# A change to a kernel

A Trainium2 kernel in raw Bass. Each change is traced through the code before it is run; then its result is given, and at the end why.

## The inputs

From the reference program:

~~~python
kernel_name = 'mk_vit_tower_cls_d2_tok_img2048_r4_7a0588'
~~~

The reference program's inputs, by name, type and shape:

~~~text
x: float32 [16, 128, 64, 2]
cls_tok: float32 [1, 1, 512]
L0_tok_log_dt: float32 [128, 2]
L0_tok_Lambda: float32 [64, 2]
L0_attn_W_in: float32 [512, 64]
L0_attn_W_fwd: float32 [64, 128]
L0_attn_W_bwd: float32 [64, 128]
L0_attn_W_out: float32 [128, 512]
L0_attn_gamma: float32 [512]
L0_attn_beta: float32 [512]
L0_ffn_gate_w: float32 [8, 512]
L0_ffn_w_gate: float32 [8, 256, 512]
L0_ffn_w_up: float32 [8, 256, 512]
L0_ffn_w_down: float32 [8, 512, 256]
L0_ffn_sh_gate: float32 [512, 512]
L0_ffn_sh_up: float32 [512, 512]
L0_ffn_sh_down: float32 [512, 512]
L0_ffn_se_gate_w: float32 [1, 512]
L1_attn_Wq: float32 [32, 512]
L1_attn_Wk: float32 [32, 512]
L1_attn_Wog: float32 [512, 512]
L1_attn_Wig: float32 [512, 512]
L1_attn_g_weight: float32 [512]
L1_ffn_gate_w: float32 [8, 512]
L1_ffn_w_gate: float32 [8, 512, 352]
L1_ffn_w_up: float32 [8, 512, 352]
L1_ffn_w_down: float32 [8, 352, 512]
L1_ffn_sw_gate: float32 [512, 1408]
L1_ffn_sw_up: float32 [512, 1408]
L1_ffn_sw_down: float32 [1408, 512]
L1_ffn_shared_gate_w: float32 [512, 1]
~~~

## The kernel

This version passes the check below. Parts that the changes do not touch are left out, as marked.

~~~python
from contextlib import ExitStack
import concourse.bass as bass
import numpy as np
from concourse import mybir
F32 = mybir.dt.float32
F32R = mybir.dt.float32r
I32 = mybir.dt.int32
U32 = mybir.dt.uint32
ALU = mybir.AluOpType
ACT = mybir.ActivationFunctionType
AX = mybir.AxisListType
P = 128
NB = 16
NH = 128
NS = 64
L = 512
D = 512
KD = D // P
T = NB + 1
NCOL = NB * NH
NTOK = NB * (NH + 1)
SEQ = NH + 1
NQ = 4
QC = 512
LN_EPS = 1e-5
SILU_SCALE = 32 ** -0.5
TB = 8
TI, TJ = 8, 64
# ... lines 29 to 33 left out
class Chain:
    def __init__(self, eng, sem, base=0):
        self.eng, self.sem, self.base, self.n = eng, sem, base, 0
    def put(self, ins):
        self.n += 1
        ins.then_inc(self.sem, 1)
    def wait(self):
        self.eng.wait_ge(self.sem, self.base + self.n)
    def link(self, ins):
        self.put(ins)
        self.wait()
# ... lines 45 to 49 left out
def is_first(i):
    return isinstance(i, int) and i == 0
def bc(ap, dim, n):
    shape = list(ap.shape)
    shape[dim] = n
    return ap.to_broadcast(shape)
class Arena:
    def __init__(self, tensor, at=0, origin=0):
        self.tensor, self.at, self.origin = tensor, at, origin
    def take(self, *shape, rows=P, dt=F32):
        size = int(np.prod(shape))
        flat = self.tensor[0:rows, self.at - self.origin:self.at - self.origin + size]
        self.at += size + size % 2
        assert self.at - self.origin <= self.tensor.shape[1], self.at
        if dt != F32:
            flat = flat.bitcast(dt)
        if len(shape) == 1:
            return flat
        names = [f"d{k}" for k in range(len(shape))]
        return flat.rearrange(f"p ({' '.join(names)}) -> p {' '.join(names)}",
                              **{n: s for n, s in zip(names[1:], shape[1:])})
def tokenizer(nc, sem, sb, ps, d, h0, hb, h_in):
    a = Arena(sb)
    HH, NG = NH // 2, 3
# ... lines 74 to 151 left out
    def vector(v):
        c = Chain(v, dch)
        v.wait_ge(par_in, 8 * 16)
        def exp_parts(x):
            X, N, R, PM, S, NI = x, en, er, ep, es, eni
# ... lines 157 to 168 left out
        c.link(v.scalar_tensor_tensor(out=dt, in0=ep, scalar=1.0, in1=es, op0=ALU.add, op1=ALU.mult))
# ... lines 170 to 175 left out
        c.link(v.scalar_tensor_tensor(out=ktf, in0=kc[:, 1, 0:NK], scalar=pos[:, 0:1], in1=kc[:, 0, 0:NK], op0=ALU.mult, op1=ALU.add))
# ... lines 177 to 184 left out
        c.link(v.scalar_tensor_tensor(out=t0, in0=t0, scalar=-MAGIC, in1=p1, op0=ALU.add, op1=ALU.subtract))
        c.put(v.tensor_scalar(p1, t0, -1.0, None, ALU.mult))
        c.link(v.tensor_scalar(q, fb, V2, None, ALU.mult))
        c.put(v.scalar_tensor_tensor(out=q, in0=fa, scalar=V3, in1=q, op0=ALU.mult, op1=ALU.add))
        c.link(v.tensor_scalar(t0, fb, V1, None, ALU.mult))
        c.link(v.scalar_tensor_tensor(out=t0, in0=fa, scalar=V2, in1=t0, op0=ALU.mult, op1=ALU.add))
# ... lines 191 to 227 left out
        c.link(v.scalar_tensor_tensor(out=em, in0=es, scalar=-1.0, in1=em, op0=ALU.add, op1=ALU.add))
# ... lines 229 to 237 left out
        c.put(v.scalar_tensor_tensor(out=xr, in0=dr, scalar=lam[:, 0:1], in1=s0, op0=ALU.mult, op1=ALU.subtract))
        c.link(v.scalar_tensor_tensor(out=xi, in0=dr, scalar=lam[:, 1:2], in1=s1, op0=ALU.mult, op1=ALU.add))
        c.put(v.tensor_tensor(s0, xr, xr, ALU.mult))
        c.link(v.tensor_tensor(s1, xi, xi, ALU.mult))
        c.link(v.scalar_tensor_tensor(out=s0, in0=s0, scalar=1e-7, in1=s1, op0=ALU.add, op1=ALU.add))
# ... lines 243 to 254 left out
        c.link(v.scalar_tensor_tensor(out=ncai, in0=ncai, scalar=-1.0, in1=ncar, op0=ALU.mult, op1=ALU.subtract))
        v.tensor_tensor(ncar, tb, ta, ALU.subtract).then_inc(tabr, 1)
        v.wait_ge(w_in, 64)
        for k in range(NHC):
# ... lines 259 to 266 left out
            for b in range(2):
                h8 = slice(k * HC + b * H8, k * HC + (b + 1) * H8)
                o8 = slice(b * H8, (b + 1) * H8)
                part = ps[:, 4:6, :].rearrange("p b (h i c) -> p (b h) i c", i=TI, c=NB)
# ... lines 271 to 273 left out
                v.tensor_tensor(U4[:, o8], U4[:, o8], part, ALU.add).then_inc(ur, 1)
# ... lines 275 to 294 left out
    def scalar(s):
# ... lines 296 to 311 left out
        for k in range(NHC):
# ... lines 313 to 317 left out
            for b in range(2):
                s.wait_ge(prod, 2 * k + b + 1)
                s.activation(ob[:, u, b * QC:(b + 1) * QC], ps[:, 2 * u + b, :], ACT.Copy).then_inc(evac, 1)
    def tensor(t):
        for k in range(NHC):
            u = k % 2
            t.wait_ge(br, 3 * k + 3)
            for b in range(2):
# ... lines 326 to 328 left out
                for h in range(H8):
                    hh = H8 * b + h
                    o = ps[:, 2 * u + b, h * TJ:(h + 1) * TJ]
                    mm = t.matmul(o, ub[:, u, hh, :], bb[:, u, hh, :], start=True, stop=True)
                mm.then_inc(prod, 1)
# ... lines 334 to 345 left out
def early(t):
    return isinstance(t, int) and t < 2
class Norm:
# ... lines 349 to 357 left out
    def closed(self, c):
        self.count += c.n
# ... lines 360 to 376 left out
    def solve_some(self, v, c, tiles, eps=LN_EPS):
# ... lines 378 to 408 left out
def scan_layer(nc, sem, sb, ps, d, h_in, g, at):
    a = Arena(sb, at)
    hb, xn, xnT, yb, ident, norm = g.h, g.xn, g.xnT, g.y, g.ident, g.norm
# ... lines 412 to 415 left out
    F = (lambda x: x.rearrange("p b s -> p (b s)"))
# ... lines 417 to 449 left out
    def vector(v):
        v.wait_ge(h_in[0], 32)
        norm.clear(v)
        c = norm.chain(v)
        for tiles in GROUPS:
            for t in tiles:
                if t % NQ == 0:
                    v.wait_ge(h_in[t // NQ], 16 if t == NB else 32)
                norm.take_stats(v, hb, t)
                c.n += 1
            norm.solve_some(v, c, tiles)
            for t in tiles:
                norm.apply(v, xn, hb, t).then_inc(xr, 1)
# ... lines 463 to 477 left out
        def y_stats(n):
            r = tile_rows(n)
            v.wait_ge(outp, YORDER.index(n) + 1)
            c.put(v.bn_stats(norm.stats[0:r, n, :], ps[0:r, y_bank(n), :]))
            stats_at[n] = c.base + c.n
        def y_mean(n):
            r = tile_rows(n)
            v.wait_ge(norm.sem, stats_at[n])
            c.put(v.bn_aggr(norm.mv[0:r, n, :], norm.stats[0:r, n, :]))
            aggr_at[n] = c.base + c.n
        def y_gamma(n):
            r = tile_rows(n)
            y = ps[0:r, y_bank(n), :]
            v.wait_ge(norm.sem, aggr_at[n])
            v.scalar_tensor_tensor(out=y if n in own else yb[0:r, n, :], in0=y, scalar=norm.mv[0:r, n, 0:1], in1=gam[0:r], op0=ALU.subtract, op1=ALU.mult).then_inc(yr, 1)
# ... lines 493 to 500 left out
        norm.newton(v, c, norm.mv[:, :, 1], 1.0, LN_EPS)
        norm.closed(c)
        y_solved.append(norm.count)
        v.wait_ge(hbr, T)
        v.wait_ge(yr, T)
        def h_own(k):
            n = own[k]
            r = tile_rows(n)
            v.scalar_tensor_tensor(out=hb[0:r, n, :], in0=ps[0:r, y_bank(n), :], scalar=norm.rstd[0:r, n:n + 1], in1=hb[0:r, n, :], op0=ALU.mult, op1=ALU.add).then_inc(hr, 1)
        def own_stats(k):
            v.wait_ge(hr, k + 1)
            norm.take_stats(v, hb, own[k])
        def lent_stats(k):
            v.wait_ge(tch, k + 1)
            norm.take_stats(v, hb, lent[k])
# ... lines 516 to 519 left out
        for k in range(FREED):
            lent_stats(k)
            what, i = todo.pop(0)
            what(i)
        for what, i in todo:
            what(i)
    def gpsimd(p):
# ... lines 527 to 535 left out
        for k, n in enumerate(lent):
# ... lines 537 to 539 left out
    def scalar(s):
# ... lines 541 to 552 left out
        s.wait_ge(norm.sem, y_solved[0])
        for n in lent:
            r = tile_rows(n)
            s.activation(yb[0:r, n, :], yb[0:r, n, :], ACT.Copy, scale=norm.rstd[0:r, n:n + 1]).then_inc(ctr, 1)
    def tensor(t):
        t.wait_ge(w_in, 3 * 16)
        def project(cols, w, bank):
            for k in range(KD):
                mm = t.matmul(ps[:, bank, 0:w], win[:, k, :], xnT[:, k, cols], start=(k == 0), stop=(k == KD - 1))
            mm.then_inc(zp, 1)
        for n in range(T):
# ... lines 564 to 567 left out
            if n == 7:
                project(slice(0, QC), QC, 2)
        t.wait_ge(tev, T)
        for q in range(1, NQ):
            project(slice(q * QC, (q + 1) * QC), QC, 2 + q)
        project(slice(NCOL, NTOK), NB, 6)
        t.wait_ge(zr, NQ + 1)
        t.wait_ge(w_fb, 16 * 7)
        def gates(c, u):
            if not early(c):
# ... lines 578 to 584 left out
        for i, n in enumerate(YORDER):
# ... lines 586 to 591 left out
    def done(sp):
        sp.wait_ge(hr, KEPT)
        sp.wait_ge(tch, FREED)
    return sync, vector, gpsimd, scalar, tensor, done
NE = 8
NTILE = (2 * NTOK + NE * (P - 1)) // P
NSLOT = NTILE * P
# ... lines 599 to 604 stand in the diff
    hb, ident, norm = g.h, g.ident, g.norm
    xn = Arena(g.low).take(T, D)
    NF = -(-F // P)
    FR = [min(P, F - P * f) for f in range(NF)]
    GW, DW = KD * 2 * F, NF * D
    EW = GW + DW
    SGW = KD * 2 * SF
    ex = g.experts[:, 0:NE * EW].rearrange("p (e w) -> p e w", e=NE)
    exg, exd = (lambda e, k, j, w: ex[:, e, k * 2 * F + j:k * 2 * F + j + w]), (lambda e, f, r: ex[0:r, e, GW + f * D:GW + (f + 1) * D])
    r = Arena(g.rounded, g.y_at, g.y_at)
    xnL = r.take(KD, NTOK)
    wrh, wrl = r.take(KD, NE + 1), r.take(KD, NE + 1)
# ... lines 617 to 631 stand in the diff
    lg, oh0, oh1, t8, mm8 = (a.take(T, NE) for _ in range(5))
    sg, m1, m2, wt = a.take(T), a.take(T), a.take(T), a.take(2, T)
    iota, iot, valid = a.take(NE), a.take(NTILE), a.take(T)
    tri, ones = xg[:, 0, 0:P], xg[:, 0, P:2 * P]
    cnt, base, incl, one8 = (a.take(NE) for _ in range(4))
    cni = a.take(NE, dt=I32)
    slot_u, pos_u, tmp_u = a.take(2, T, dt=U32), a.take(2, T, dt=U32), a.take(T, dt=U32)
    tab, idx = a.take(T, 2, 2), a.take(NTILE, 2)
    tab_u, idx_u = tab.bitcast(U32), idx.bitcast(U32)
    cmp = Arena(g.high, w.at, g.high_at).take(NTILE * NE).rearrange("p (t e) -> p t e", e=NE)
    etab = a.take(NTILE)
    eti = a.take(NTILE, dt=I32)
    xd, slots, hd = dram["xn"], dram["slots"], dram["h"]
    xd_rows, hd_rows = by_sequence(xd), by_sequence(hd)
    xr, turned, tev = sem(name + "_xn_ready"), sem(name + "_turned"), sem(name + "_xnT_ready")
    r_in, rp, sgm = sem(name + "_router_loaded"), sem(name + "_scores_and_ranks"), sem(name + "_sigmoids")
    w_in, whr, wlr = sem(name + "_weights_loaded"), sem(name + "_weights_hi"), sem(name + "_weights_lo")
    wrr, xl, scp, scr = sem(name + "_router_split"), sem(name + "_xnT_lo_ready"), sem(name + "_scoresT"), sem(name + "_scoresT_ready")
    gu, silr, mulr = sem(name + "_gate_up"), sem(name + "_silu"), sem(name + "_hidden_raw")
# ... lines 651 to 657 stand in the diff
    tx, txr = sem(name + "_rows_turned"), sem(name + "_rowsT_ready")
    eg, esr, ehr = sem(name + "_e_gate_up"), sem(name + "_e_silu"), sem(name + "_e_hidden")
    th, thr = sem(name + "_e_hidden_turned"), sem(name + "_e_hiddenT_ready")
    ed, eyr = sem(name + "_e_down"), sem(name + "_e_out_ready")
    yst = [sem(f"{name}_e_out_stored{u}") for u in range(2)]
    hst = sem(name + "_h_stored")
    def load_block(sp, name2, dst_g, dst_d, b, s):
        sp.dma_start(dst_g, d[name2 + "_gate_up"][b].rearrange("p k f -> p (k f)")).then_inc(s, 16)
        full = NF if FR[-1] == P else NF - 1
        sp.dma_start(dst_d(slice(0, P), 0, full), d[name2 + "_down"][b, 0:full * P, :].rearrange("(f p) n -> p f n", p=P)).then_inc(s, 16)
        if full < NF:
            sp.dma_start(dst_d(slice(0, FR[-1]), full, NF), d[name2 + "_down"][b, full * P:F, :].unsqueeze(1)).then_inc(s, 16)
    def load_expert(sp, e, s):
        load_block(sp, name, ex[:, e, 0:GW], lambda r, f0, f1: ex[r, e, GW + f0 * D:GW + f1 * D].rearrange("p (f n) -> p f n", n=D), e, s)
    def sync(sp):
        before(sp)
        sp.dma_start(wr, d[name + "_router"]).then_inc(r_in, 16)
        for dst, src in ((iota, d["iota8"]), (iot, d["iota_tiles"])):
# ... lines 676 to 700 left out
        sp.dma_start(idx_u, slots.rearrange("(p t) o -> p t o", t=NTILE)).then_inc(ix, 16)
        def more(b):
            sp.wait_ge(wlr, b)
            sp.wait_ge(whr, b)
            shared(b)
        with sp.Fori(3, NSH) as b:
            more(b)
        sp.wait_ge(e_in[0], 2 * 16 * WD)
        sp.sem_inc(rt, 1)
        for q in range(NQ):
            sp.wait_ge(acc, (NSH - 1) * T + unit_rank(4 * q + 3) + 1)
            sp.dma_start(hd_rows[1:SEQ, 4 * q:4 * q + 4], hb[:, 4 * q:4 * q + 4, :]).then_inc(hst, 16)
        sp.wait_ge(acc, NSH * T)
        sp.dma_start(hd_rows[0], hb[0:NB, NB, :]).then_inc(hst, 16)
        sp.wait_ge(dn, NSH * T)
        for e in range(2, NE):
            load_expert(sp, e, e_in[e // 2])
        for k in range(1, NE // 2):
            sp.wait_ge(e_in[k], 2 * 16 * WD)
            sp.sem_inc(rt, 1)
    def stored(sp):
        for u in range(2):
            sp.wait_ge(yst[u], 16 * (NTILE // 2))
    def blocks(eng, body):
        pairs = (NSH - 2) // 2
# ... lines 726 to 728 left out
            body(2 * i + 2, 0)
        for b in range(2 * pairs + 1, NSH):
            body(b, b % 2)
    ACT_STEPS = [("silu", 0), ("silu", 1), ("hi", 0), ("hi", 1), ("silu", 2), ("hi", 2), ("split", 0),
                 ("silu", 3), ("hi", 3), ("silu", 4), ("hi", 4)]
    DVE_STEPS = [("early", 4), ("mul", 0), ("mul", 1), ("late", 4), ("lo", 0), ("lo", 1), ("early", 1), ("mul", 2), ("late", 1),
                 ("lo", 2), ("early", 2), ("split", 0), ("mul", 3), ("late", 2), ("lo", 3), ("early", 3), ("mul", 4), ("late", 3), ("lo", 4)]
# ... lines 736 to 756 stand in the diff
        return isinstance(b, int) and b == NSH - 1
    def vector(v):
        norm.solve(v)
        def lo(t, u):
            v.wait_ge(tev, t + 1)
            r = tile_rows(t)
            src = ps[:, u, 0:KD * r].rearrange("p (k n) -> p k n", k=KD)
            cols = slice(NCOL, NTOK) if r == NB else bass.ds(t * P, P)
            v.tensor_tensor(xnL[:, :, cols], src, xnT[:, :, cols], ALU.subtract).then_inc(xl, 1)
        def ready(t):
            norm.apply(v, xn, hb, t).then_inc(xr, 1)
        for t in range(3):
            ready(t)
        def quarter(q):
            for j in range(4):
                ready(4 * q + j + 3)
                lo(4 * q + j, j)
            if is_first(q):
                v.wait_ge(r_in, 7 * 16)
                v.wait_ge(wrr, 1)
                v.tensor_tensor(wrl, wr, wrh, ALU.subtract).then_inc(wrr, 1)
        looped(v, NQ - 1, quarter)
        ready(NB - 1)
        lo(NB - 4, 0)
        ready(NB)
        for j in range(1, 5):
            lo(NB - 4 + j, j % 4)
        def split(b, u):
            v.wait_ge(whr, b + 1)
            v.tensor_tensor(whl[:, u, 1], wraw, whl[:, u, 0], ALU.subtract).then_inc(wlr, 1)
        split(0, 0)
        c = norm.chain(v)
        c.link(v.memset(lg, 0.0))
        c.put(v.memset(sg, 0.0))
        v.wait_ge(rp, T)
        s3 = ps[:, 3, 0:T * 16].rearrange("p (t e) -> p t e", e=16)
        c.put(v.tensor_copy(lg[:, 0:NB, :], s3[:, 0:NB, 0:NE]))
        c.put(v.tensor_copy(lg[0:NB, NB, :], s3[0:NB, NB, 0:NE]))
        c.wait()
        c.put(v.tensor_copy(sg[:, 0:NB], s3[:, 0:NB, NE]))
        c.link(v.tensor_copy(sg[0:NB, NB:T], s3[0:NB, NB, NE:NE + 1]))
        io = bc(iota.unsqueeze(1), 1, T)
        wide = (lambda x: bc(x.unsqueeze(2), 2, NE))
        for m, oh in ((m1, oh0), (m2, oh1)):
            c.link(v.tensor_reduce(m, lg, AX.X, ALU.max))
            c.link(v.tensor_tensor(t8, lg, wide(m), ALU.is_ge))
            c.link(v.scalar_tensor_tensor(out=t8, in0=t8, scalar=-16.0, in1=io, op0=ALU.mult, op1=ALU.add))
            c.link(v.tensor_reduce(wt[:, 0, :], t8, AX.X, ALU.min))
            c.link(v.tensor_tensor(oh, t8, wide(wt[:, 0, :]), ALU.is_equal))
            c.link(v.scalar_tensor_tensor(out=lg, in0=oh, scalar=-3.0e38, in1=lg, op0=ALU.mult, op1=ALU.add))
        c.link(v.tensor_tensor(wt[:, 0, :], m1, m2, ALU.subtract))
        v.tensor_tensor(wt[:, 1, :], m2, m1, ALU.subtract).then_inc(rt, 1)
        for oh in (oh0, oh1):
            c.put(v.tensor_tensor(oh, oh, wide(valid), ALU.mult))
        c.wait()
# ... lines 812 to 844 stand in the diff
                    v.wait_ge(silr, b * NU + m + 1)
                    v.tensor_tensor(unit_sil(m), unit_sil(m), unit_banks(m)[1], ALU.mult).then_inc(mulr, 1)
                elif what == "lo":
                    v.wait_ge(hir, b * NU + m + 1)
                    v.tensor_tensor(unit_hid(m, 1), unit_sil(m), unit_hid(m, 0), ALU.subtract).then_inc(hidr, 1)
                elif what == "split":
                    if not is_last(b):
                        split(b + 1, 1 - u)
                elif m < NU - 1:
# ... lines 854 to 859 stand in the diff
                v.wait_ge(dn, b * T + r + 1)
                if not is_first(b):
                    v.wait_ge(acc, b * T + r + 1 - (T - 4 if m == NU - 1 else T))
                v.scalar_tensor_tensor(out=hb[0:rows, t, :], in0=ps[0:rows, 4 + r % 3, :], scalar=sg[0:rows, t:t + 1],
                                       in1=hb[0:rows, t, :], op0=ALU.mult, op1=ALU.add).then_inc(acc, 1)
        blocks(v, block)
        adds(NSH - 1, NU - 1, unit_tiles(NU - 1))
        def hidden(t, u):
            v.wait_ge(esr, t + 1)
            if not early(t):
                v.wait_ge(th, t - 1)
            v.tensor_tensor(ehid[:, u], esil[:, u], e_up(u), ALU.mult).then_inc(ehr, 1)
        def out_rows(t, u):
            v.wait_ge(ed, t + 1)
            if not early(t):
                v.wait_ge(yst[u], 16 * halves(t))
            v.tensor_scalar(ey[:, u], ps[:, 6 + u, :], idx[:, bass.ds(t, 1), 1], None, ALU.mult).then_inc(eyr, 1)
        def hidden_turned(t, u):
            v.wait_ge(th, t + 1)
            if not early(t):
# ... lines 880 to 887 left out
        hidden(NTILE - 1, 1)
        out_rows(NTILE - 2, 0)
        hidden_turned(NTILE - 1, 1)
        out_rows(NTILE - 1, 1)
# ... lines 892 to 894 left out
    def e_up(u):
        return ps[:, u, F:2 * F] if 2 * F <= QC else ps[:, 2 * u + 1, 0:F]
    def e_gate(u):
        return ps[:, u, 0:F] if 2 * F <= QC else ps[:, 2 * u, 0:F]
    def tiles_1_on(eng, body):
# ... lines 900 to 902 left out
        looped(eng, NTILE // 2 - 1, pair)
    def gpsimd(p):
        p.wait_ge(rt, ROUTED)
        p.wait_ge(zs, 16)
        p.wait_ge(sgm, 1)
        def scatter(t, u):
            r = tile_rows(t)
            for j in range(2):
                p.indirect_dma_start(out=slots, out_offset=bass.IndirectOffsetOnAxis(ap=pos_u[0:r, j, t:t + 1], axis=0),
# ... lines 912 to 915 left out
        p.wait_ge(rp, T + 1)
        for t in range(NTILE + LAG):
            if t < NTILE:
# ... lines 919 to 931 left out
    def scalar(s):
# ... lines 933 to 935 left out
        def split(b, u):
            s.wait_ge(w_in, 32 * (b + 1))
            if not (isinstance(b, int) and b < 2):
                s.wait_ge(dn, b * T - T)
            s.activation(whl[:, u, 0], wraw, ACT.Copy).then_inc(whr, 1)
        def quarter(q):
            for j in range(4):
                turn(4 * q + j, j)
            if is_first(q):
# ... lines 945 to 949 left out
        for q in range(NU):
            s.wait_ge(scp, q + 1)
            cols, w = (slice(NCOL, NTOK), NB) if q == NQ else (slice(q * QC, (q + 1) * QC), QC)
            s.activation(scT[:, cols], ps[0:NE + 1, score_bank(q), 0:w], ACT.Copy).then_inc(scr, 1)
        s.wait_ge(rt, DIFFERENCES)
        s.activation(tab[:, :, :, 1].rearrange("p t j -> p j t"), wt, ACT.Sigmoid).then_inc(sgm, 1)
        s.activation(sg, sg, ACT.Sigmoid).then_inc(sgm, 1)
        def block(b, u):
            for what, m in ACT_STEPS:
                if what == "silu":
                    s.wait_ge(gu, b * NU + m + 1)
                    if not (is_first(b) and m < 3):
                        s.wait_ge(hidr, unit_before(b, m))
                    s.activation(unit_sil(m), unit_banks(m)[0], ACT.Silu).then_inc(silr, 1)
# ... lines 964 to 970 stand in the diff
        blocks(s, block)
        def rows_turned(t, u):
            s.wait_ge(tx, t + 1)
            if not early(t):
                s.wait_ge(eg, t - 1)
            s.activation(xgT[:, u].rearrange("p k n -> p (k n)"), ps[:, 4, :], ACT.Copy).then_inc(txr, 1)
        def silu(t, u):
            s.wait_ge(eg, t + 1)
            if not early(t):
# ... lines 980 to 985 left out
        silu(NTILE - 1, 1)
    def tensor(t):
        def split_products(out, lhs, rhs, ks):
            for k in range(ks):
                for i, (x, y) in enumerate(((0, 0), (0, 1), (1, 0))):
                    mm = t.matmul(out, lhs(k, x), rhs(k, y), start=(k == 0 and i == 0),
                                  stop=(k == ks - 1 and i == 2))
            return mm
        xT = (xnT, xnL)
        wrs = (wrh, wrl)
        def scores(q):
            cols, w = (slice(NCOL, NTOK), NB) if q == NQ else (slice(q * QC, (q + 1) * QC), QC)
            split_products(ps[0:NE + 1, score_bank(q), 0:w], lambda k, p: wrs[p][:, k, :], lambda k, p: xT[p][:, k, cols], KD).then_inc(scp, 1)
# ... lines 999 to 1012 left out
        for n in range(T):
            r = tile_rows(n)
            t.wait_ge(scr, n // 4 + 1)
            cols = slice(NCOL, NTOK) if r == NB else slice(n * P, (n + 1) * P)
            t.transpose(ps[0:r, 3, 16 * n:16 * n + NE + 1], scT[:, cols], ident[0:NE + 1, 0:NE + 1]).then_inc(rp, 1)
        def ranks():
            t.wait_ge(rt, CHOICES)
            t.matmul(ps[:, 6, 64:64 + T * NE], tri, mm8.rearrange("p t e -> p (t e)"), start=True, stop=True)
            t.matmul(ps[:, 6, 256:256 + T * NE], ones, mm8.rearrange("p t e -> p e t"), start=True, stop=True).then_inc(rp, 1)
        PARTS = ((0, 0), (0, 1), (1, 0))
        def block(b, u):
            def weights(k, p, j):
                return whl[:, u, p, k * 2 * SF + j * SF:k * 2 * SF + (j + 1) * SF]
            t.wait_ge(wlr, b + 1)
            t.wait_ge(whr, b + 1)
            for m in range(1, NU):
                units = (0, 1) if m == 1 else (m,)
                for x in units:
                    if not (is_first(b) and x < 3):
                        t.wait_ge(mulr, unit_before(b, x))
                if m > 1:
                    before = [(b, u, tile) for tile in unit_tiles(m - 1)]
                elif is_first(b):
                    before = []
                else:
                    before = [(b - 1, 1 - u, tile) for tile in unit_tiles(NU - 1)]
                step = 0
                for j in range(2):
# ... lines 1041 to 1047 stand in the diff
                            step += 1
                            if before and step in (16, 20):
                                down(*before.pop(0))
                for args in before:
                    down(*args)
                if m == 1 and is_first(b):
# ... lines 1054 to 1063 stand in the diff
                t.wait_ge(acc, b * T - (1, 0, 2)[r])
            split_products(ps[0:rows, 4 + r % 3, :], lambda k, p: unit_hid(m, p)[:, j * P:j * P + rows],
                           lambda k, p: whl[:, u, p, SGW:], 1).then_inc(dn, 1)
        blocks(t, block)
        for tile in unit_tiles(NU - 1):
            down(NSH - 1, (NSH - 1) % 2, tile)
        def turn_rows(n, u):
# ... lines 1071 to 1076 left out
        def gate_up(n, u):
            e = t.value_load(eti[0:1, bass.ds(n, 1)], min_val=0, max_val=NE - 1)
            t.wait_ge(rt, e // 2 + ROUTED + 1)
            t.wait_ge(txr, n + 1)
            if not early(n):
                t.wait_ge(ehr, n - 1)
            if 2 * F <= QC:
                for k in range(KD):
                    mm = t.matmul(ps[:, u, 0:2 * F], xgT[:, u, k], exg(e, k, 0, 2 * F), start=(k == 0), stop=(k == KD - 1))
            else:
                for j in range(2):
                    for k in range(KD):
                        mm = t.matmul(ps[:, 2 * u + j, 0:F], xgT[:, u, k], exg(e, k, j * F, F), start=(k == 0), stop=(k == KD - 1))
            mm.then_inc(eg, 1)
# ... lines 1091 to 1097 left out
        def expert_down(n, u):
            e = t.value_load(eti[0:1, bass.ds(n, 1)], min_val=0, max_val=NE - 1)
            t.wait_ge(thr, n + 1)
            if not early(n):
                t.wait_ge(eyr, n - 1)
            for f in range(NF):
                mm = t.matmul(ps[:, 6 + u, :], ehT[0:FR[f], u, f, :], exd(e, f, FR[f]), start=(f == 0), stop=(f == NF - 1))
            mm.then_inc(ed, 1)
        t.wait_ge(acc, NSH * T)
# ... lines 1107 to 1116 left out
        gate_up(NTILE - 1, 1)
        expert_down(NTILE - 2, 0)
        turn_hidden(NTILE - 1, 1)
        expert_down(NTILE - 1, 1)
    return sync, vector, gpsimd, scalar, tensor, stored, ed
def gla_layer(nc, sem, sb, ps, d, hd, h_in, h_got, g, before, stored):
    hb, ident, norm = g.h, g.ident, g.norm
    KH, BL, NBL, NG = 32, 32, 4, 4
    ROWS3 = 2 * KH + NB
    xn = Arena(g.low).take(T, D)
    raw = Arena(g.gla_raw, g.y_at, g.y_at)
    wqk, wog, wig = raw.take(KD, 2 * KH), raw.take(KD, D), raw.take(KD, D)
    gw, mask = raw.take(D), raw.take(P)
    f = Arena(g.gla_rounded, raw.at, raw.at)
    wo, wi = f.take(2, KD, D), f.take(2, KD, D)
    xT = f.take(2, 2, KD, P)
    atcF, xc3, xwc3, accF = f.take(NB, P), f.take(D), f.take(D), f.take(NG * P)
    a = Arena(sb, f.at)
# ... lines 1135 to 1137 left out
    assert a.at <= g.high_at
    a = Arena(g.high, g.high_at, g.high_at)
    xg = a.take(2, KD, QC)
    sg, pb, xw, ats, junk = a.take(2, D), a.take(2, D), a.take(2, D), a.take(2, P), a.take(D)
    F = (lambda x: x.rearrange("p b s -> p (b s)"))
# ... lines 1143 to 1152 left out
    ORDER = [NB] + list(range(NB))
# ... lines 1154 to 1157 left out
    bands = [slice(KH * q, KH * q + KH) for q in range(NG)]
# ... lines 1159 to 1171 left out
    def vector(v):
        c = norm.chain(v)
        for tiles in GROUPS:
            for n in tiles:
                if n % NQ == 0:
                    v.wait_ge(h_in[n // NQ], h_got[n // NQ] + 16)
                norm.take_stats(v, hb, n)
                c.n += 1
            norm.solve_some(v, c, tiles)
            for n in tiles:
                norm.apply(v, xn, hb, n).then_inc(xr, 1)
# ... lines 1183 to 1194 left out
        for w, to in ((wog, wo), (wig, wi)):
            v.tensor_tensor(to[:, 1], w, to[:, 0], ALU.subtract).then_inc(wsp, 1)
        v.wait_ge(c3, 4)
        v.wait_ge(xr, 1)
        v.tensor_tensor(xc3[KH:KH + NB], xn[0:NB, NB, :], xc3[0:NB], ALU.subtract).then_inc(c3, 1)
# ... lines 1200 to 1202 left out
        starts = slice(1, SEQ, BL)
# ... lines 1204 to 1216 left out
        for q, band in enumerate(bands):
            for j in range(3):
                at = KH * j + NG * q
# ... lines 1220 to 1222 left out
        def low_part(j):
# ... lines 1224 to 1226 left out
            v.tensor_tensor(xT[:, j % 2, 1, :, 0:r], ps[:, TB2[j % 2], 0:KD * r].rearrange("p (k n) -> p k n", k=KD),
                            xT[:, j % 2, 0, :, 0:r], ALU.subtract).then_inc(xl, 1)
        def masked(j):
# ... lines 1230 to 1234 left out
            if n == NB:
                diag = ident[0:NB, 0:NB].rearrange("p (q b) -> p q b", b=NG)
                v.tensor_tensor(ats[0:NB, j % 2, 0:NB].rearrange("p (q b) -> p q b", b=NG), bc(ps[0:NB, AT_BANK, 0:NG].unsqueeze(1), 1, NG), diag, ALU.mult).then_inc(atr, 1)
            else:
                v.tensor_tensor(ats[:, j % 2, :], ps[:, AT_BANK, 0:P], mask, ALU.mult).then_inc(atr, 1)
        def cls_attention():
            v.wait_ge(atcr, 1)
            v.tensor_tensor(accF[2 * KH:ROWS3], ps[2 * KH:ROWS3, ACC_BANK, :], accF[2 * KH:ROWS3], ALU.subtract).then_inc(atcr, 1)
# ... lines 1243 to 1246 left out
        def cls_xw():
            v.wait_ge(xwr, 1)
            v.wait_ge(c3, 7)
            v.tensor_tensor(xwc3[KH:KH + NB], ps[0:NB, XW_BANK, :], xwc3[0:NB], ALU.subtract).then_inc(c3, 1)
# ... lines 1251 to 1259 left out
        def finish(js):
            cols = slice(js[0], js[-1] + 1)
            norm.newton(v, c, ss[:, cols], 1.0 / D, LN_EPS, cols)
            for j in js:
# ... lines 1264 to 1266 left out
                v.scalar_tensor_tensor(out=hb[0:r, n, :], in0=xn[0:r, n, :], scalar=norm.rstd[0:r, j:j + 1], in1=hb[0:r, n, :], op0=ALU.mult, op1=ALU.add).then_inc(hr, 1)
# ... lines 1268 to 1297 left out
    def scalar(s):
        s.wait_ge(w_in, 5 * 16)
        for w, to in ((wog, wo), (wig, wi)):
# ... lines 1301 to 1338 left out
        def high_part(j):
# ... lines 1340 to 1342 left out
            s.activation(xT[:, j % 2, 0, :, 0:r], ps[:, TB2[j % 2], 0:KD * r].rearrange("p (k n) -> p k n", k=KD), ACT.Copy).then_inc(tev, 1)
# ... lines 1344 to 1375 left out
    def tensor(t):
        t.wait_ge(w_in, 5 * 16)
        def project(q):
            w, bank = (NB, CLS_BANK) if q < 0 else (QC, QK_BANKS[q])
            t.wait_ge(tev, 1 if q < 0 else 4 * q + 5)
            for k in range(KD):
                mm = t.matmul(ps[0:2 * KH, bank, 0:w], wqk[:, k, :], xg16[:, k, :] if q < 0 else xg[:, q % 2, k, :], start=(k == 0), stop=(k == KD - 1))
            mm.then_inc(qk, 1)
        for i, n in enumerate(ORDER):
# ... lines 1385 to 1401 left out
        def rows_by(j, w, out, stop):
            r = rows_of(ORDER[j])
            for k in range(KD):
                for i, (x, y) in enumerate(PARTS):
                    mm = t.matmul(out[0:r], xT[:, j % 2, x, k, 0:r], w[:, y, k, :], start=(k == 0 and i == 0), stop=(stop and k == KD - 1 and i == 2))
            return mm
# ... lines 1408 to 1417 left out
        def attend(j):
# ... lines 1419 to 1421 left out
            if n == NB:
                t.wait_ge(kbr, 1)
                t.wait_ge(qkr, 2)
                mm = t.matmul(ps[0:NB, AT_BANK, 0:NG], kcz[:, 0, 0:NB], qr[:, :, 0], start=True, stop=True)
            else:
                q, b = n // NG, n % NG
                for m in range(NBL):
                    mm = t.matmul(ps[:, AT_BANK, m * BL:(m + 1) * BL], kb[bands[q], m, b, 1:SEQ], qr[bands[q], b, 1 + m * BL:1 + (m + 1) * BL], start=True, stop=True)
            mm.then_inc(ap, 1)
        def cls_scores():
            t.wait_ge(bnd, 4 * NG)
            out = ps[0:ROWS3, ACC_BANK, :].rearrange("p (b n) -> p b n", b=NG)
            for m in range(NBL):
                mm = t.matmul(out[:, :, m * BL:(m + 1) * BL], kcz[:, m, :], qr[:, :, 1 + m * BL:1 + (m + 1) * BL], start=True, stop=True)
            mm.then_inc(acp, 1)
# ... lines 1437 to 1442 left out
        def outs(j):
# ... lines 1444 to 1451 left out
            mm = t.matmul(ps[0:r, O_BANKS[u], :], ats[0:r, u, 0:r], xn[0:r, n, :], start=True, stop=last)
            if not last:
                mm = t.matmul(ps[:, O_BANKS[u], :], atcF[0:ROWS3, n, :], xc3[0:ROWS3], start=False, stop=True)
            mm.then_inc(ob, 1)
            t.wait_ge(xwr, j + 1)
            mm = t.matmul(ps[0:r, G_BANKS[u], :], ats[0:r, u, 0:r], xw[0:r, u], start=False, stop=last)
            if not last:
                mm = t.matmul(ps[:, G_BANKS[u], :], atcF[0:ROWS3, n, :], xwc3[0:ROWS3], start=False, stop=True)
            mm.then_inc(gor, 1)
# ... lines 1461 to 1465 left out
        for j in range(T):
            if j >= 1 and j + 1 < T:
                turn(j + 1)
            if j + 1 < T:
                attend(j + 1)
            gate_x(j)
            if j + 1 < T:
# ... lines 1473 to 1479 stand in the diff
HELD = T * D + P + 14 * T + 8
WORDS = 51 * 1024 - HELD - HELD % 8
class Shared:
    def __init__(self, nc, sem, held, arena):
        kept = Arena(held)
        self.h = kept.take(T, D)
        self.ident = kept.take(P)
        self.norm = Norm(kept, sem("norm_chain"))
        self.xn_at = arena.at
        self.xn = arena.take(T, D)
        self.y_at = arena.at
        self.y = arena.take(T, D)
        self.xnT = arena.take(KD, NTOK)
        self.scratch_at = arena.at
        self.h_ready = sem("h_after_scan")
        self.high_at = self.y_at + ROUNDED
    def look_through(self, nc, base):
        def over(name, start, end, dt=F32):
            return nc.alloc_sbuf_tensor_at(name, [P, end - start], dt, offset=base + 4 * start)
        self.low = over("moe_xn", self.xn_at, self.y_at)
        self.rounded = over("moe_rounded", self.y_at, self.high_at, F32R)
# ... lines 1501 to 1503 left out
        self.high = over("moe_scratch", self.high_at, WORDS)
def tower(nc, d, out):
    with ExitStack() as ctx:
        def sem(name):
            return ctx.enter_context(nc.semaphore(name))
        held = ctx.enter_context(nc.sbuf_tensor("held", [P, HELD], F32))
        base = -(-nc.sbuf_base // 32) * 32
        sb = ctx.enter_context(nc.sbuf_tensor("sb", [P, WORDS], F32))
        ps = ctx.enter_context(nc.psum_tensor("ps", [P, 8, 512], F32))
        h0 = nc.dram_tensor("tokens", (NB, NH, D), F32).ap()
        dram = {"xn": nc.dram_tensor("xn_rows", (SPARE + P, D), F32).ap(),
                "slots": nc.dram_tensor("slot_tokens", (NSLOT, 2), U32).ap(),
                "h": nc.dram_tensor("h_rows", (SPARE + P, D), F32).ap()}
        arena = Arena(sb)
        g = Shared(nc, sem, held, arena)
        g.look_through(nc, base)
# ... lines 1520 to 1523 left out
        gla = gla_layer(nc, sem, sb, ps, d, dram["h"], h_in, [32] * NQ + [16], g, lambda sp: sp.wait_ge(ffn0[6], NTILE), ffn0[5])
# ... lines 1525 to 1528 left out
        def _(sp):
# ... lines 1530 to 1536 left out
            for q in range(NQ):
                part = slice(q * NTOK // NQ, (q + 1) * NTOK // NQ)
                sp.dma_start(rows[part, :], dram["h"][part, :]).then_inc(h_out, 16)
# ... lines 1540 to 1568 left out
def laid_out(i):
    f = {k: np.asarray(v) for k, v in i.items()}
    t8 = np.arange(TB)
    k0 = np.concatenate([t8, TB * t8, TJ * t8, [0.5, 1, L // 2, L]])
# ... lines 1573 to 1579 left out
    def router(gate, shared):
        return np.concatenate([gate.T, shared.reshape(D, 1)], axis=1).reshape(KD, P, -1).transpose(1, 0, 2)
    T01 = (0, 2, 1)
    a = {
# ... lines 1584 to 1595 left out
        "ffn0_sh_down": f["L0_ffn_sh_down"].T.reshape(4, P, D),
# ... lines 1597 to 1603 left out
        "ffn1_sh_down": f["L1_ffn_sw_down"].reshape(11, P, D),
        "iota_tiles": np.arange(NTILE, dtype=np.float32),
        "valid": np.arange(T * P).reshape(T, P).T < NTOK,
        "before": np.triu(np.ones((P, P)), 1),
        "ones": np.ones((P, P)),
        "cls": np.broadcast_to(f["cls_tok"][0], (NB, D)),
# ... lines 1610 to 1616 left out
    spare = np.zeros((P, NTILE, 2), np.int32)
# ... lines 1618 to 1632 left out
~~~

## The check

Each version is built for the chip and then run in the instruction-level simulator with its race detector on. The run must end, and the outputs must be finite and agree with the reference within bounds. A version can fail by a data race, a semaphore race, a deadlock, NaN or inf, wrong values, a read of memory that it has not written, or a refusal by the build. The simulator fills memory that was never written with NaN and refuses most reads of bytes that still belong to an earlier tile.

## Change 1, to the kernel above

~~~diff
--- before.py
+++ after.py
@@ -599,6 +599,7 @@
 SPARE = NTOK
 SF = P
 NU = NQ + 1
+RC = P + NB
 def by_sequence(rows):
     return rows[0:NTOK, :].rearrange("(b s) d -> s b d", s=SEQ)
 def ffn_layer(nc, sem, sb, ps, d, dram, g, name, F, NSH, before):
@@ -617,15 +618,15 @@
     r.at = g.scratch_at - KD * NTOK
     xnT = r.take(KD, NTOK)
     whl = r.take(2, 2, SGW + D)
-    hid, hidc = r.take(2, 2, QC), r.take(2, NB)
+    hid, hidc = r.take(2, 2, QC), r.take(2, RC)
     assert r.at == g.high_at
     w = Arena(g.high, g.high_at, g.high_at)
     wraw = w.take(SGW + D)
     scT = g.high[0:NE + 1, w.at - g.high_at:w.at - g.high_at + NTOK]
-    sil, silc = w.take(2, QC), w.take(NB)
+    sil, silc = w.take(2, QC), w.take(RC)
     b = Arena(g.high, max(g.xn_at + NE * EW, g.high_at), g.high_at)
     xgT, esil, ehid, ehT = b.take(2, KD, P), b.take(2, F), b.take(2, F), b.take(2, NF, P)
-    a = Arena(g.high, max(b.at, w.at - 2 * QC - NB + NTOK), g.high_at)
+    a = Arena(g.high, max(b.at, w.at - 2 * QC - RC + NTOK), g.high_at)
     ey = a.take(2, D)
     xg = a.take(2, D)
     wr = a.take(KD, NE + 1)
@@ -651,7 +652,7 @@
     hir, hidr = sem(name + "_hidden_hi"), sem(name + "_hidden_lo")
     dn, acc = sem(name + "_down"), sem(name + "_added")
     WD = 1 + (1 if FR[-1] == P else 2)
-    DIFFERENCES, CHOICES, ROUTED = 1, 2, 3
+    DIFFERENCES, CHOICES, RANKED, ROUTED = 1, 2, 3, 4
     zs, xs, rt, scat, ix = sem(name + "_slots_cleared"), sem(name + "_xn_stored"), sem(name + "_routed"), sem(name + "_slots_filled"), sem(name + "_slots_loaded")
     e_in = [sem(f"{name}_experts_loaded{k}") for k in range(NE // 2)]
     g_in = [sem(f"{name}_rows_gathered{u}") for u in range(2)]
@@ -736,21 +737,25 @@
     def score_bank(q):
         return 4 + q if q < NQ else 2
     def unit_cols(m):
-        return (slice(NCOL, NTOK), NB) if m == 0 else (slice((m - 1) * QC, m * QC), QC)
+        if m == 0:
+            return slice(NTOK - RC, NTOK)
+        return slice((m - 1) * QC, min(m * QC, NTOK - RC))
     def unit_tiles(m, late=None):
-        tiles = list(range(4 * (m - 1), 4 * m)) + ([NB] if m == 1 else [])
+        tiles = list(range(4 * (m - 1), min(4 * m, NB - 1))) + ([NB - 1, NB] if m == 1 else [])
         return tiles if late is None else tiles[2:] if late else tiles[:2]
     def unit_rank(tile):
-        return 4 if tile == NB else tile + (tile > 3)
+        return tile - NB + 5 if tile >= NB - 1 else tile + 2 * (tile > 3)
     def unit_banks(m):
         if m == 0:
-            return ps[:, 7, 0:NB], ps[:, 7, NB:2 * NB]
-        p = 2 * ((m - 1) % 2)
-        return ps[:, p, :], ps[:, p + 1, :]
+            return ps[:, 7, 0:RC], ps[:, 7, RC:2 * RC]
+        p, w = 2 * ((m - 1) % 2), unit_width(m)
+        return ps[:, p, 0:w], ps[:, p + 1, 0:w]
+    def unit_width(m):
+        return unit_cols(m).stop - unit_cols(m).start
     def unit_sil(m):
-        return silc if m == 0 else sil[:, m % 2]
+        return silc if m == 0 else sil[:, m % 2, 0:unit_width(m)]
     def unit_hid(m, part):
-        return hidc[:, part] if m == 0 else hid[:, m % 2, part]
+        return hidc[:, part] if m == 0 else hid[:, m % 2, part, 0:unit_width(m)]
     def unit_before(b, m):
         return b * NU + (m - 1 if m >= 3 else (1 - NU, -1, 0)[m])
     def is_last(b):
@@ -812,33 +817,38 @@
         v.tensor_tensor(mm8, oh0, oh1, ALU.add).then_inc(rt, 1)
         anew = t8.rearrange("p t e -> p (t e)").rearrange("p (e t) -> p e t", e=NE)
         upto = lg.rearrange("p t e -> p (t e)").rearrange("p (e t) -> p e t", e=NE)
-        c.link(v.memset(anew, 1.0))
-        c.put(v.memset(anew[:, :, 0], 0.0))
-        c.link(v.memset(one8, 1.0))
-        v.wait_ge(rp, T + 1)
         in_tile = ps[:, 6, 256:256 + T * NE].rearrange("p (e t) -> p e t", e=NE)
-        c.link(v.tensor_tensor_scan(upto.rearrange("p e t -> p (e t)"), anew.rearrange("p e t -> p (e t)"), ps[:, 6, 256:256 + T * NE], 0.0, ALU.mult, ALU.add))
-        c.link(v.tensor_scalar(cni, upto[:, :, T - 1], float(P - 1), None, ALU.add))
-        c.link(v.tensor_scalar(cni, cni, 7, None, ALU.arith_shift_right))
-        c.link(v.tensor_copy(cnt, cni))
-        c.link(v.tensor_tensor_scan(incl, one8, cnt, 0.0, ALU.mult, ALU.add))
-        c.link(v.tensor_tensor(base, incl, cnt, ALU.subtract))
-        c.link(v.tensor_scalar(base, base, float(P), None, ALU.mult))
-        c.link(v.tensor_tensor(upto, upto, in_tile, ALU.subtract))
-        c.link(v.tensor_tensor(upto, upto, bc(base.unsqueeze(2), 2, T), ALU.add))
-        c.link(v.tensor_tensor(mm8, ps[:, 6, 64:64 + T * NE].rearrange("p (t e) -> p t e", e=NE), upto.rearrange("p e t -> p t e"), ALU.add))
-        for j, oh in enumerate((oh0, oh1)):
-            c.link(v.tensor_tensor(t8, oh, mm8, ALU.mult))
-            c.link(v.tensor_reduce(m1, t8, AX.X, ALU.add))
-            c.link(v.tensor_copy(slot_u[:, j], m1))
-            c.link(v.tensor_scalar(tmp_u, slot_u[:, j], P - 1, None, ALU.bitwise_and))
-            c.link(v.tensor_scalar(pos_u[:, j], slot_u[:, j], 7, None, ALU.logical_shift_right))
-            c.link(v.scalar_tensor_tensor(out=pos_u[:, j], in0=tmp_u, scalar=float(NTILE), in1=pos_u[:, j], op0=ALU.mult, op1=ALU.add))
-        c.link(v.tensor_tensor(cmp, bc(iot.unsqueeze(2), 2, NE), bc(incl.unsqueeze(1), 1, NTILE), ALU.is_ge))
-        c.link(v.tensor_reduce(etab, cmp, AX.X, ALU.add))
-        v.tensor_scalar(eti, etab, float(NE - 1), None, ALU.min).then_inc(rt, 1)
-        norm.closed(c)
-        v.wait_ge(sgm, 2)
+        def segments():
+            c.link(v.memset(anew, 1.0))
+            c.put(v.memset(anew[:, :, 0], 0.0))
+            c.link(v.memset(one8, 1.0))
+            v.wait_ge(rp, T + 1)
+            c.link(v.tensor_tensor_scan(upto.rearrange("p e t -> p (e t)"), anew.rearrange("p e t -> p (e t)"), ps[:, 6, 256:256 + T * NE], 0.0, ALU.mult, ALU.add))
+            c.link(v.tensor_scalar(cni, upto[:, :, T - 1], float(P - 1), None, ALU.add))
+            c.link(v.tensor_tensor(upto, upto, in_tile, ALU.subtract))
+            v.tensor_tensor(mm8, ps[:, 6, 64:64 + T * NE].rearrange("p (t e) -> p t e", e=NE), upto.rearrange("p e t -> p t e"), ALU.add).then_inc(rt, 1)
+            c.link(v.tensor_scalar(cni, cni, 7, None, ALU.arith_shift_right))
+            c.link(v.tensor_copy(cnt, cni))
+            c.link(v.tensor_tensor_scan(incl, one8, cnt, 0.0, ALU.mult, ALU.add))
+        def slots_of():
+            c.link(v.tensor_tensor(base, incl, cnt, ALU.subtract))
+            c.link(v.tensor_scalar(base, base, float(P), None, ALU.mult))
+            v.wait_ge(rt, RANKED)
+            c.link(v.tensor_tensor(mm8, mm8, bc(base.unsqueeze(1), 1, T), ALU.add))
+            for j, oh in enumerate((oh0, oh1)):
+                c.link(v.tensor_tensor(t8, oh, mm8, ALU.mult))
+                c.link(v.tensor_reduce(m1, t8, AX.X, ALU.add))
+                c.link(v.tensor_copy(slot_u[:, j], m1))
+                c.link(v.tensor_scalar(tmp_u, slot_u[:, j], P - 1, None, ALU.bitwise_and))
+                c.link(v.tensor_scalar(pos_u[:, j], slot_u[:, j], 7, None, ALU.logical_shift_right))
+                c.link(v.scalar_tensor_tensor(out=pos_u[:, j], in0=tmp_u, scalar=float(NTILE), in1=pos_u[:, j], op0=ALU.mult, op1=ALU.add))
+            v.wait_ge(sgm, 2)
+        def tile_experts():
+            c.link(v.tensor_tensor(cmp, bc(iot.unsqueeze(2), 2, NE), bc(incl.unsqueeze(1), 1, NTILE), ALU.is_ge))
+            c.link(v.tensor_reduce(etab, cmp, AX.X, ALU.add))
+            v.tensor_scalar(eti, etab, float(NE - 1), None, ALU.min).then_inc(rt, 1)
+            norm.closed(c)
+        ROUTING = {("mul", 1): segments, ("lo", 1): slots_of, ("early", 1): tile_experts}
         def block(b, u):
             for what, m in DVE_STEPS:
                 if what == "mul":
@@ -854,6 +864,8 @@
                     adds(b, m, unit_tiles(m, what == "late"))
                 elif not is_first(b):
                     adds(b - 1, m, unit_tiles(m, what == "late"))
+                if is_first(b) and (what, m) in ROUTING:
+                    ROUTING[what, m]()
         def adds(b, m, tiles):
             for t in tiles:
                 rows, r = tile_rows(t), unit_rank(t)
@@ -964,7 +976,7 @@
                 elif what == "hi":
                     s.wait_ge(mulr, b * NU + m + 1)
                     if not (is_first(b) and m < 3):
-                        s.wait_ge(dn, b * T + (unit_rank(unit_tiles(m - 2)[3]) + 1 if m >= 3 else (5 - T, 13 - T, 0)[m]))
+                        s.wait_ge(dn, b * T + (unit_rank(unit_tiles(m - 2)[3]) + 1 if m >= 3 else (6 - T, 14 - T, 0)[m]))
                     s.activation(unit_hid(m, 0), unit_sil(m), ACT.Copy).then_inc(hir, 1)
                 elif not is_last(b):
                     split(b + 1, 1 - u)
@@ -1041,7 +1053,7 @@
                     for k in range(KD):
                         for i, (x, y) in enumerate(PARTS):
                             for unit in units:
-                                mm = t.matmul(unit_banks(unit)[j], weights(k, x, j), xT[y][:, k, unit_cols(unit)[0]],
+                                mm = t.matmul(unit_banks(unit)[j], weights(k, x, j), xT[y][:, k, unit_cols(unit)],
                                               start=(k == 0 and i == 0), stop=(k == KD - 1 and i == 2))
                                 if j == 1 and k == KD - 1 and i == 2:
                                     mm.then_inc(gu, 1)
@@ -1054,10 +1066,11 @@
                     ranks()
         def down(b, u, tile):
             rows, r = tile_rows(tile), unit_rank(tile)
-            m = 0 if tile == NB else tile // 4 + 1
-            j = 0 if tile == NB else tile % 4
+            m, j = (0, tile - NB + 1) if tile >= NB - 1 else (tile // 4 + 1, tile % 4)
             if j == 0:
                 t.wait_ge(hidr, b * NU + m + 1)
+            if is_first(b) and r == 2:
+                t.wait_ge(rt, RANKED)
             if r >= 3:
                 t.wait_ge(acc, b * T + r - 2)
             elif not is_first(b):
@@ -1473,7 +1486,7 @@
                 xw_of(j + 1)
             outs(j)
     return sync, vector, gpsimd, scalar, tensor, hr
-ROUNDED = 2 * KD * NTOK + 448 + 4 * (2 * KD * P + D) + 4 * QC + 2 * NB
+ROUNDED = 2 * KD * NTOK + 448 + 4 * (2 * KD * P + D) + 4 * QC + 2 * RC
 GLA_RAW = KD * 64 + 2 * KD * D + D + P
 GLA_ROUNDED = 2 * 2 * KD * D + 4 * KD * P + NB * P + 3 * D
 EXPERTS = NE * (KD * 2 * 352 + 3 * D)
~~~

### Trace

1. The hunks in order.
 - Hunk 1 adds `RC = P + NB` = 144.
 - Hunk 2 widens `hidc` and `silc` to RC and changes the start of arena `a`.
 - Hunk 3 adds `RANKED` = 3 and makes `ROUTED` 4 on semaphore `rt`.
 - Hunk 4 moves tile 15 from unit 4 into unit 0, which alters `unit_cols`, `unit_tiles`, `unit_rank`, `unit_banks` and the widths.
 - Hunk 5 splits the routing into `segments`, `slots_of` and `tile_experts`.
 - Hunk 6 calls them inside block 0.
 - Hunk 7 changes the `dn` counts for "hi".
 - Hunk 8 uses the new slice in the matmul.
 - Hunk 9 changes the unit and column in `down` and adds a wait on `RANKED`.
 - Hunk 10 enlarges ROUNDED.

2. Space. NTOK = 2064. In `g.rounded`, `xnT` ends at 16960, `whl` adds 6144, `hid` 2048 and `hidc` 288, giving 25440. The new ROUNDED is 16512 + 448 + 6144 + 2048 + 288 = 25440, so `assert r.at == g.high_at` holds. `high_at` is xn_at + 34144. With F = 352, `b` still starts at xn_at + 34816, because EW = 4352, and it ends at xn_at + 38016. The other bound for `a` is 34144 + 1536 + 2064 = 37744, so with F = 352 `a` does not move. `cmp` takes 320 words at 34144 + 2704 = 36848, below `a`. In the other layer the printed takes on `g.high` sum to 7936, ending at 42080. HELD is 9078, so WORDS is 52224 - 9078 - 6 = 43140. That leaves 1060 words (4240 bytes); lines 1143 to 1152 are left out and cannot be summed.

3. Units and ranks. `unit_tiles(1)` is [0,1,2,3,15,16], units 2 and 3 have four tiles each, and unit 4 has [12,13,14]. `unit_rank` gives 0..3 for tiles 0..3, 4 for tile 15, 5 for tile 16, 6 for tile 4, 13 for tile 11 and 14, 15, 16 for tiles 12, 13, 14. The ranks form a permutation of 0..16 and follow the order of the downs and adds. Unit 4 covers columns 1536 to 1920, width 384. Unit 0 covers 1920 to 2064; its slices j = 0 and j = 1 are 128 and 16 wide.

4. PSUM. Unit 0 uses bank 7, columns 0:144 and 144:288. The loop over j finishes the first group before the second group's `start`, so clearing that bank's bits, as the Trainium skill's PSUM page describes, cannot cut off an open sum. The bank rotation `4 + r % 3` waits for rank r - 3; across blocks, ranks 0, 1, 2 follow ranks 15, 16, 14, which `(1, 0, 2)[r]` matches with T = 17.

5. Could the down of rank 2 overwrite the routing counts in bank 6? `segments` reads them in the scan, in the subtraction of `in_tile`, and last in the `mm8` add, which raises `rt` to 3. Tensor has `t.wait_ge(rt, RANKED)` at r == 2 in block 0. That closes it, provided nothing else raises `rt` early. `sp.sem_inc(rt, 1)` comes after the load of `slots`, which follows the scatters gated by `ROUTED`; the `scat` wait itself lies in left-out lines.

6. Does the moved routing hang? Tensor computes units 0 and 1, raises `gu`, then runs `ranks()`, which needs only CHOICES = 2 from before the blocks. Vector passes ("mul", 0) and ("mul", 1), then `segments` meets `rp` T + 1. Hidden counts 1 and 2 follow ("lo", 0) and ("lo", 1). Tile 0 goes down at step 16 of m = 2, so early 1 is reached. Rank 5 needs `acc` 3, from late 1 after ("mul", 2), which needs `gu` 3; that is raised at step 24, before the leftover downs. No cycle appears. `slots_of` ends with `v.wait_ge(sgm, 2)`, before the first add reads `sg`.

7. Routing values. `mm8` now holds rank plus prefix, and `base` is added later through `bc(base.unsqueeze(1), 1, T)`, giving [P, T, NE]. `cni` is taken before `upto` is reduced, and each dependent step is linked or waits on `rt`. The algebra equals the removed form.

8. "hi" waits. m = 0 needs the previous block's ranks 4 and 5: 6 - T. m = 1 reuses unit 3's buffer, whose last rank is 13: 14 - T. m = 3 waits for rank 3 + 1, m = 4 for rank 9 + 1. All are consistent. The add's wait for unit 4, `T - 4`, demands at most bT + 4 at rank 16, already reached by then.

9. `unit_rank` has another caller, outside the diff, in `sync`: `sp.wait_ge(acc, (NSH - 1) * T + unit_rank(4 * q + 3) + 1)`, followed by a DMA of `hb[:, 4 * q:4 * q + 4, :]`. Does the count still cover four tiles? q = 0: tile 3, rank 3, count +4, which covers tiles 0..3. q = 1: tile 7, rank 9, count +10, which covers tiles 4..7. q = 2: tile 11, rank 13, count +14, which covers tiles 8..11. q = 3: tile 15, whose rank was the block's last (16) and is now 4, so the count is +5.

10. At q = 3 the DMA reads tiles 12, 13, 14 and 15. Tile 15 was added at rank 4, but tiles 12, 13 and 14 are added at counts +15, +16 and +17. The strongest earlier wait on sync is q = 2's +14, so the q = 3 wait passes at once. The vector adds for these tiles come last, through early and late of unit 4 and the final `adds(NSH - 1, NU - 1, ...)`, each writing `hb[0:rows, t, :]` and raising `acc`.

11. Does another line order them? `sp.wait_ge(e_in[0], ...)` concerns weight loads only. `sp.wait_ge(acc, NSH * T)` stands after the q = 3 store has been issued. The vector adds never wait on `hst`. So the store's read of `hb` tiles 12 to 14 is unordered with the vector writes. The Trainium skill's DMA page says DMA engines do not wait on semaphores; only the issuing sequencer's wait gates them, and this one is too small.

12. Weighing. Layout, PSUM rotation, routing and hang checks closed on the printed lines. The stale store count remains, present on every schedule because no wait exists. If timing lands badly, old rows would also reach DRAM as wrong values, but the detector should meet the unordered accesses to `hb` first. The forecast is a data race between the q = 3 store and the last three adds.

Verdict before the run: it fails with a data race (chance of passing: 4 in 100).

### Result

The version failed with a data race.

~~~text
RaceCondition: Single-core race (core 0)
WRITE(held) without proper synchronization with prior op READ(held) that updates ffn0_h_stored to 64, but this WRITE only waited on ffn0_h_stored >= 0. The prior op is SDMA packets on HWDGE queue of SP (qSPDynamicHW) engines 0,1,2,3,4,5,6,7,8,9,10,11,12,13,14,15 (#171 on engine 0).
Prior Instruction I-269 :  SP DMACopy wait:S[ffn0_added]>=56 out=[dt.float32@h_rows_set+793088:[[512, 128], [66048, 4], [1, 512]]] in=[dt.float32@held_set+6144:[[9078, 128], [512, 4], [1, 512]]] queue=qSPDynamicHW mode=Copy oob_is_err=True cce_op=AluOpType.bypass single_packet=False ant_dge_precooked=True  update:S[ffn0_h_stored]+=16
Current Instruction I-1679 : DVE TensorScalarPtr wait:S[ffn0_added]>=53 out=[dt.float32@held_set+6144:[[9078, 128], [1, 512]]] in=[dt.float32@ps_set+3072:[[4096, 128], [1, 512]], dt.float32@moe_scratch_54_set+6376:[[8996, 128], [1, 1]], dt.float32@held_set+6144:[[9078, 128], [1, 512]]] op0=AluOpType.mult reverse0=False op1=AluOpType.add reverse1=False apply_transpose=False is_tensor_scalar_addr=False is_scalar_tensor_tensor=True is_tensor_tensor_scan=False negate_second_output=False  update:S[ffn0_added]++1
~~~

## Trying a fix

Steps 9 and 10 found this: the q = 3 store I-269 waits for `ffn0_added` >= 56 = 3 * 17 + 4 + 1, and add I-1679 writes tile 12 at `held` offset 6144 = 12 * 512. The wait must use the highest rank among its four tiles.

~~~diff
--- before.py
+++ after.py
@@ -710,5 +710,5 @@
         sp.sem_inc(rt, 1)
         for q in range(NQ):
-            sp.wait_ge(acc, (NSH - 1) * T + unit_rank(4 * q + 3) + 1)
+            sp.wait_ge(acc, (NSH - 1) * T + max(unit_rank(n) for n in range(4 * q, 4 * q + 4)) + 1)
             sp.dma_start(hd_rows[1:SEQ, 4 * q:4 * q + 4], hb[:, 4 * q:4 * q + 4, :]).then_inc(hst, 16)
         sp.wait_ge(acc, NSH * T)
~~~

The highest ranks are 3, 9, 13 and 16, so the first three counts stay and the q = 3 count becomes NSH * T, after the adds of tiles 12 to 14. The next line on `sync` already waits for that count, so no new cycle arises. The remaining risk is a second fault that the first one hid, in the expert phase, the second feed-forward layer or a left-out line; the other printed uses of `unit_rank` agree. Chance of passing: 88 in 100.

The patched version passed the check.

The run confirms the patched wait and shows no second fault in the simulator; the patched version was not run on a chip. The patch cures the fault: the q = 3 store waits for the three adds that it lacked, and the counts for q = 0, 1 and 2 stay. It adds no more order than needed and gives up only the overlap that raced.

## Why change 1 failed

The rule, from the code and the message: a store must wait for the count of the latest add among the tiles it reads. Before the change the last tile of each four had the highest rank, 16 for tile 15, so waiting for it covered all four. The Trainium skill's DMA page says only the issuing sequencer waits, not the DMA engines, so a chip could store rows without their last shared-expert term (not run).

The trace in hindsight. The forecast was right. Steps 9 and 10 decided it, by evaluating the unchanged caller of `unit_rank` for all four q and comparing q = 3 with the adds of tiles 12 to 14; step 11 found no other order. One clause of step 10 is wrong: early and late of unit 4 in block b call `adds(b - 1, ...)`, so the last block's adds of tiles 12 to 14 come only from the final `adds(NSH - 1, NU - 1, ...)`. Its counts +15 to +17 and its conclusion hold. Step 1 says that hunk 2 changes the start of arena `a`; with F = 352 only the expression changes, and `a` does not move, as step 2 computes. Step 5 rested on a left-out `scat` wait, and step 2 left part of one space sum open. The patched version passed with only the store's wait changed, so neither open point hid a fault that the check could find.

To carry over. When a change reorders the ranks behind a counting semaphore, recompute every wait that uses the rank function, unchanged callers included. Unless another wait gives the same order, a wait that covers a group of tiles must reach at least the count of the group's highest rank.
